# A change to a kernel

A Trainium2 kernel in raw Bass. Each change is traced through the code before it is run; then its result is given, and at the end why.

## The inputs

The reference program's inputs, by name, type and shape:

~~~text
L0_attn_x: float32 [4, 512, 256]
L0_attn_wq_codes: float32 [256, 2048]
L0_attn_wq_scales: float32 [8, 2048]
L0_attn_bq: float32 [2048]
L0_attn_wk_codes: float32 [256, 2048]
L0_attn_wk_scales: float32 [8, 2048]
L0_attn_bk: float32 [2048]
L0_attn_wv_codes: float32 [256, 2048]
L0_attn_wv_scales: float32 [8, 2048]
L0_attn_bv: float32 [2048]
L0_attn_wo_codes: float32 [2048, 256]
L0_attn_wo_scales: float32 [64, 256]
L0_attn_bo: float32 [256]
L0_ffn_W: float32 [256, 256]
L0_ffn_gate_w: float32 [8, 256]
L0_ffn_A: float32 [8, 16, 256]
L0_ffn_B: float32 [8, 256, 16]
L0_c: float32 [4, 256]
L0_wmod: float32 [256, 1536]
~~~

## The kernel

This version passes the check below. Parts that the changes do not touch are left out, as marked.

~~~python
import concourse.bass as bass
from concourse import mybir
from contextlib import ExitStack
def kernel_body(
    nc: bass.Bass,
    x: bass.AP,
    wq_codes: bass.AP,
    wq_scales: bass.AP,
    bq: bass.AP,
    wk_codes: bass.AP,
    wk_scales: bass.AP,
    bk: bass.AP,
    wv_codes: bass.AP,
    wv_scales: bass.AP,
    bv: bass.AP,
    wo_codes: bass.AP,
    wo_scales: bass.AP,
    bo: bass.AP,
    ffn_w: bass.AP,
    gate_w: bass.AP,
    lora_a: bass.AP,
    lora_b: bass.AP,
# ... lines 23 to 25 left out
):
    f32 = mybir.dt.float32
    f32r = mybir.dt.float32r
    ALU = mybir.AluOpType
    ACT = mybir.ActivationFunctionType
    AX = mybir.AxisListType
    B, S, D = x.shape
    FEAT = wq_codes.shape[1]
    HD = 128
    P = 128
    PAIRS = FEAT // (2 * HD)
    PW = 2 * HD
    DC = D // P
    QT = S // P
    BLK = D // wq_scales.shape[0]
    NB = P // BLK
    SPB = 2
    SPP = SPB * B
    EXP, RANK = lora_a.shape[0], lora_a.shape[1]
    ER = EXP * RANK
    O = ffn_w.shape[0]
    LORA_ALPHA = 16.0
    EPS = 1e-5
    MODS = wmod.shape[1] // P
    SA, CA, GA, SB, CB, GB = (DC * i for i in range(6))
    NT = B * QT
    SCORE_SCALE = float(HD) ** -0.5
    assert D == 256 and S == 512 and ER == P and B == 4
    with ExitStack() as ctx:
        def sb(name, shape, dt=f32):
            return ctx.enter_context(nc.sbuf_tensor(name, shape, dt))
        def sem(name):
            return ctx.enter_context(nc.semaphore(name))
        ident = sb("ident", [P, P])
        x_nat = sb("x_nat", [P, NT, D])
        hT_hi = sb("hT_hi", [P, DC, B * S], f32r)
        hT_lo = sb("hT_lo", [P, DC, B * S], f32r)
        hT32 = sb("hT32", [P, 2, S])
# ... lines 64 to 66 left out
        w_hi = {m: sb(f"w{m}_hi", [P, 2, PW], f32r) for m in "qkvo"}
        w_lo = {m: sb(f"w{m}_lo", [P, 2, PW], f32r) for m in "qkvo"}
        stage = sb("stage", [P, 8, 2 * PW])
        def staged(i):
            return {m: stage[:, i + 2 * "qkvo".index(m)].rearrange("p (c n) -> p c n", c=2) for m in "qkvo"}
        codes, scales = staged(0), staged(1)
        w32 = scales
# ... lines 74 to 79 left out
        G = P // 32
# ... lines 81 to 94 left out
        NH = FEAT // P
        VECS = 3 * NH
# ... lines 97 to 103 left out
        modT = sb("modT", [P, MODS, B])
# ... lines 105 to 112 left out
        ones = sb("ones", [P, 1, 1])
        one = ones[:, 0]
# ... lines 115 to 136 left out
        GROUPS = ((0, 1, 2), (3,))
        GT = 3 * QT
# ... lines 139 to 144 left out
        wmat = scratch[:, 5 * GT * EXP:5 * GT * EXP + NT * EXP].rearrange("p (t e) -> p t e", e=EXP)
        def bank(name):
            return ctx.enter_context(nc.psum_tensor(name, [P, S], f32))
        score_ps = [bank(f"score{i}") for i in range(QT)]
        qv_ps, ky_ps = bank("qv"), bank("ky")
        o_ps = [bank("o"), bank("y")]
        y_ps = [o_ps[1], score_ps[3]]
        y_end = [score_ps[2], o_ps[0]]
        end_ps = [*score_ps[0:3], qv_ps]
        f_banks = [*score_ps[0:2], *y_ps, score_ps[2], score_ps[0], o_ps[0], ky_ps]
        ident_0, ident_ok, iota_ok, half_ok = (sem(n) for n in ("ident_0", "ident_ok", "iota_ok", "half_ok"))
        ld_c, c_tr, ld_vec, vec_tr, vec_ok, ld_wmod, ld_wmod2, ld_ffn = (
            sem(n) for n in ("ld_c", "c_tr", "ld_vec", "vec_tr", "vec_ok", "ld_wmod", "ld_wmod2", "ld_ffn"))
        ld_x_first, ld_x1_first, ld_b = sem("ld_x_first"), sem("ld_x1_first"), sem("ld_b")
        ld_x = [sem(f"ld_x{b}") for b in range(B)]
        ld_w = {m: sem(f"ld_w{m}") for m in "qkvo"}
        ld_w_first = {m: sem(f"ld_w{m}_first") for m in "qkvo"}
        ld_rows = {m: sem(f"ld_rows_{m}") for m in "qkv"}
        h0_hi, h1_hi, shift0_ok, z_act_ok = sem("h0_hi"), sem("h1_hi"), sem("shift0_ok"), sem("z_act_ok")
        half_mm, half_hi, half_lo = ({m: sem(f"{m}_half_{n}") for m in "qk"} for n in ("mm", "hi", "lo"))
        rows_zero, block_zero = sem("rows_zero"), sem("block_zero")
        block_ok, rows_mm = sem("block_ok"), {m: sem(f"rows_{m}_mm") for m in "qkv"}
        c_exped, silu_step, mod_mm, mod_ok = (sem(n) for n in ("c_exped", "silu_step", "mod_mm", "mod_ok"))
        mod2_mm, guard_step, guard_ok, gate_tr, gate_ev, gate_kept, ld_ga, ld_gb = (
            sem(n) for n in ("mod2_mm", "guard_step", "guard_ok", "gate_tr", "gate_ev", "gate_kept", "ld_ga", "ld_gb"))
        bo_mm, bo_ok, bv_zero, ld_bo, bv_ok, ga_bo_ok = (sem(n) for n in ("bo_mm", "bo_ok", "bv_zero", "ld_bo", "bv_ok", "ga_bo_ok"))
        zb_ok, shift_ok, zin_ok, hb_hi = sem("zb_ok"), sem("shift_ok"), sem("zin_ok"), sem("hb_hi")
        end_tr, end_hi_ok, p_lo_dve = sem("end_tr"), sem("end_hi_ok"), sem("p_lo_dve")
        dense_mm, neg_ok = sem("dense_mm"), sem("neg_ok")
        xb_ok = [sem(f"xb_ok{b}") for b in range(B)]
        silu_ok = sem("silu_ok")
        bias_ok = sem("bias_ok")
        ffn_tr, ffn_ev = sem("ffn_tr"), sem("ffn_ev")
        ln_step, ln_var, ln_rstd, z_ok = (sem(n) for n in ("ln_step", "ln_var", "ln_rstd", "z_ok"))
        h_tr, h_ev, h_hi, h_lo = (sem(n) for n in ("h_tr", "h_ev", "h_hi", "h_lo"))
        w_prod = {m: sem(f"w{m}_prod") for m in "qkvo"}
        wq_scaled = sem("wq_scaled")
        w_hi_ok = {m: sem(f"w{m}_hi_ok") for m in "qkvo"}
# ... lines 183 to 196 left out
        gate_dram = nc.dram_tensor("gate_rows", (B, 2, D), f32, kind="Internal").ap()
        mod_cols = wmod.rearrange("(c p) n -> p c n", p=P)
        CODES = dict(q=wq_codes, k=wk_codes, v=wv_codes, o=wo_codes)
        SCALES = dict(q=wq_scales, k=wk_scales, v=wv_scales, o=wo_scales)
        LDW = 16 * 3
        LDW_FIRST = 16 * 5
        INPUT_AT = {1: 2, 3: 3}
        INPUT_BANKS = {0: score_ps[2:4], 1: o_ps, 2: o_ps, 3: (o_ps[0], ky_ps)}
        def batch_of(s):
            return (s % SPP) // SPB
        def tokens(b):
            return slice(b * S, (b + 1) * S)
        def ag_view(b, u):
            return (qv_ps if b else y_ps[0], ky_ps)[u][:, 0:2 * (ER + EXP)].rearrange("p (t n) -> p t n", t=2)
        def v_view(bank):
            return bank[:, :].rearrange("p (t f) -> p t f", t=2)
        def hwT_bank(b):
            return qv_ps
        MOVED = 16 * G * G
        def landed(p, s):
            return MOVED * (SPP // 2) * p + MOVED * (s // 2 + 1)
        def flat(v):
            return v.rearrange("p i k q -> p (i k q)")
        def turned(par, kt):
            return pT32[:, par, :, :, kt, :].rearrange("p a i q -> p i a q")
        def load_weights(queue, m, p):
# ... lines 223 to 230 left out
            cols = CODES[m].rearrange("(c p) f -> p c f", p=P)
            queue.dma_start(codes[m][:, :, :], cols[:, :, bass.ds(PW * p, PW)]).then_inc(ld_w[m], 16)
            for c in range(DC):
                start = PW * p + c * NB * FEAT
                src = bass.AP(SCALES[m].tensor, start, [[FEAT, NB], [0, BLK], [1, PW]])
                queue.dma_start(scales[m][:, c], src).then_inc(ld_w[m], 16)
        def load_first(queue, m):
            if m == "o":
                rows = CODES[m].rearrange("(h p) d -> p h d", p=P)[:, 0:2]
            else:
                rows = CODES[m].rearrange("(c p) f -> p c f", p=P)[:, :, 0:PW]
            queue.dma_start(codes[m][:, :, :], rows).then_inc(ld_w_first[m], 16)
            if m == "o":
                for a in range(NB):
                    src = bass.AP(SCALES[m].tensor, a * D, [[0, BLK], [NB * D, 2], [1, PW]])
                    queue.dma_start(scales[m][BLK * a:BLK * (a + 1)], src).then_inc(ld_w_first[m], 16)
        def load_rows(queue, m):
            src = bass.AP(SCALES[m].tensor, 0, [[FEAT, NB], [NB * FEAT, 2], [1, PW]])
            queue.wait_ge(rows_zero, 1 + "kqv".index(m))
            queue.dma_start(scale_rows[m][0:NB], src).then_inc(ld_rows[m], 16)
        def first_scales(m):
            return {"q": o_ps[0], "k": o_ps[1], "v": score_ps[1]}[m][:, :].rearrange("p (c n) -> p c n", c=2)
        mod_banks = (ky_ps, qv_ps)
        half_banks = dict(q=(qv_ps, o_ps[0]), k=(ky_ps, o_ps[1]))
        def half_tokens(u):
            return slice(u * S // 2, (u + 1) * S // 2)
        def split(t, kt):
            return t[:, kt].rearrange("p (i a q) -> p i a q", i=QT, a=G)
# ... lines 259 to 266 left out
            def load_x(b):
                sp.dma_start(x_nat[:, b * QT:(b + 1) * QT], x[b].rearrange("(p t) d -> p t d", p=P)).then_inc(ld_x[b], 16)
# ... lines 269 to 278 left out
            def pair(p, first=False, last=False):
                for s in range(SPP - 1 if last else SPP):
                    n = SPP * p + s
                    par = s % 2
                    sp.wait_ge(pB_ok, QT * (n + 1))
                    for a in range(G):
                        for g in range(G):
                            sp.dma_start(flat(pT32[32 * g:32 * (g + 1), par, a]),
                                         flat(pB[32 * a:32 * (a + 1), par, g])).then_inc(p_land[par], 16)
# ... lines 288 to 297 left out
        def _(pool):
# ... lines 299 to 303 left out
            pool.memset(minus_half[:, :], -0.5).then_inc(half_ok, 1)
            pool.memset(ones[:, :, :], 1.0).then_inc(half_ok, 1)
            pool.memset(minus_one[:, :], -1.0).then_inc(half_ok, 1)
            for e in range(EXP):
                pool.memset(iota8[:, :, e:e + 1], float(e)).then_inc(iota_ok, 1)
            pool.wait_ge(half_ok, 3)
            def inverse_std(i):
                pool.wait_ge(ln_var, i + 1)
                if 0 < i < 2 * B - 1:
                    pool.tensor_tensor(mv[:, i % B, :, 0], mv[:, i % B, :, 0], minus_one[:, :].to_broadcast([P, QT]),
                                       ALU.mult).then_inc(neg_ok, 1)
                pool.tensor_tensor(rstd[:, i % B], var_eps[:, i % B], minus_half[:, :].to_broadcast([P, QT]),
                                   ALU.pow).then_inc(ln_rstd, 1)
                if 0 < i < 2 * B - 1:
                    pool.wait_ge(ln_rstd, i + 1)
                    pool.wait_ge(neg_ok, i)
                    pool.tensor_tensor(shift[:, i % B], rstd[:, i % B], mv[:, i % B, :, 0], ALU.mult).then_inc(shift_ok, 1)
            def product(m, p):
                if isinstance(p, int) and p == 0:
                    pool.wait_ge(ld_w_first[m], LDW_FIRST)
                else:
                    pool.wait_ge(ld_w[m], LDW * p)
                if m == "q":
                    pool.wait_ge(wq_scaled, p)
                pool.tensor_tensor(w32[m][:, :, :], codes[m][:, :, :], scales[m][:, :, :], ALU.mult).then_inc(w_prod[m], 1)
            def parts(m, p, j):
                if m == "v":
                    cut, done = (slice(None), slice(None), slice(None)), p
                elif m == "o":
                    cut, done = (slice(None), j, slice(None)), 2 * p + j
                else:
                    cut, done = (slice(None), slice(None), slice(j * HD, (j + 1) * HD)), 2 * p + j
                pool.wait_ge(w_prod[m], p + 1)
                pool.tensor_tensor(w_hi[m][cut], w32[m][cut], one[:, 0:1].to_broadcast([P, PW]) if m == "o" else ones[:, 0:1].to_broadcast([P, 2, HD if m in "qk" else PW]), ALU.mult).then_inc(w_hi_ok[m], 1)
                pool.wait_ge(w_hi_ok[m], done + 1)
                pool.tensor_tensor(w_lo[m][cut], w32[m][cut], w_hi[m][cut].bitcast(f32), ALU.subtract).then_inc(w_ok[m], 1)
            def input_lo(b):
                for c in range(DC):
                    if b == 1 and c == 0:
                        pool.wait_ge(h_hi, 2)
                    elif b == 1:
                        pool.wait_ge(h1_hi, 1)
                    else:
                        pool.wait_ge(hb_hi, DC * (b - 2) + c + 1)
                    pool.tensor_tensor(hT_lo[:, c, tokens(b)], hT32[:, c], hT_hi[:, c, tokens(b)].bitcast(f32),
                                       ALU.subtract).then_inc(h_lo, 1)
            def prob_low(n, par, kts=range(QT)):
                for kt in kts:
                    pool.wait_ge(p_hi_ok, QT * n + kt + 1)
                    pool.tensor_tensor(split(pT_lo, kt), turned(par, kt), split(pT_hi, kt).bitcast(f32),
                                       ALU.subtract).then_inc(p_lo_ok, 1)
            inverse_std(0)
            parts("k", 0, 0)
            parts("q", 0, 0)
            parts("q", 0, 1)
            inverse_std(1)
            parts("v", 0, 0)
            parts("k", 0, 1)
            def gate(b):
                pool.wait_ge(y_ok, QT * (SPP * (PAIRS - 1) + SPB * (b + 1)))
                pool.wait_ge(ld_ga, 16)
                pool.tensor_tensor(y_acc[:, b * QT:(b + 1) * QT], y_acc[:, b * QT:(b + 1) * QT],
                                   ga_row[:, b:b + 1].to_broadcast([P, QT, D]), ALU.mult).then_inc(yg_ok[b], 1)
            def add_gated_bo(b):
                pool.wait_ge(ld_ga, 16)
                pool.wait_ge(bo_ok, 1)
                if b >= 2:
                    pool.wait_ge(xb_ok[b - 2], 1)
                pool.tensor_tensor(ga_bo[:, b % 2], ga_row[:, b], bo_row[:, :], ALU.mult).then_inc(ga_bo_ok, 1)
                pool.wait_ge(ga_bo_ok, b + 1)
                pool.tensor_tensor(x_nat[:, b * QT:(b + 1) * QT], x_nat[:, b * QT:(b + 1) * QT],
                                   ga_bo[:, b % 2:b % 2 + 1].to_broadcast([P, QT, D]), ALU.add).then_inc(xb_ok[b], 1)
            def times_gb(b):
                pool.wait_ge(ffn_ev, 2)
                pool.wait_ge(ld_gb, 16)
                pool.tensor_tensor(w_gb[b], wT[:, :, :], gb_row[:, b:b + 1].to_broadcast([P, DC, O]), ALU.mult).then_inc(wg_ok[b], 1)
                pool.tensor_tensor(b_gb[b], bT[:, :], gb_row[:, b], ALU.mult).then_inc(wg_ok[b], 1)
            def pair(p, first=False, last=False):
                for s in range(SPP):
# ... lines 383 to 393 left out
                    elif not last:
# ... lines 395 to 402 left out
                        elif s > 5:
                            if s == 7:
                                pool.wait_ge(w_hi_ok["v"], p + 2)
                                pool.tensor_tensor(w_lo["v"][:, :, :], w32["v"][:, :, :], w_hi["v"][:, :, :].bitcast(f32),
                                                   ALU.subtract).then_inc(w_ok["v"], 1)
# ... lines 408 to 440 left out
            N = SPP * PAIRS
            def weighted_rows(b):
                g = (0, 0, 0, 1)[b]
                pool.wait_ge(wmat_ok, g + 1)
                rows = lora[b].rearrange("p t (e r) -> p (t e) r", e=EXP)
                weights = wmat[:, b * QT:(b + 1) * QT].rearrange("p t e -> p (t e)")
                pool.tensor_tensor(rows, rows, weights.unsqueeze(2).to_broadcast([P, QT * EXP, RANK]), ALU.mult).then_inc(hw_ok, 1)
            inverse_std(B + 1)
            gate(2)
            pool.wait_ge(yg_ok[2], 1)
            pool.wait_ge(xb_ok[2], 1)
            rows = slice(2 * QT, 3 * QT)
            pool.tensor_tensor(x_nat[:, rows], y_acc[:, rows], x_nat[:, rows], ALU.add).then_inc(x1_ok, 1)
            inverse_std(B + 2)
            inverse_std(B + 3)
# ... lines 456 to 458 left out
        def _(act):
# ... lines 460 to 468 left out
            def scale_codes(p):
                act.wait_ge(ld_w["q"], LDW * p)
                act.wait_ge(w_prod["q"], p)
                act.activation(codes["q"][:, :, :], codes["q"][:, :, :], ACT.Copy, scale=SCORE_SCALE).then_inc(wq_scaled, 1)
            def modulation_out(c):
                act.wait_ge(mod_mm, c + 1)
                act.activation(modT[:, SA + c], mod_banks[c][:, 0:B], ACT.Copy).then_inc(mod_ok, 1)
                act.activation(modT[:, CA + c], mod_banks[c][:, B:2 * B], ACT.Copy, bias=1.0).then_inc(mod_ok, 1)
                act.wait_ge(mod_ok, 2 * (c + 1))
            def input_high(b, c, bank):
                act.wait_ge(h_tr, DC * b + c + 1)
                if b:
                    act.wait_ge(h_lo, DC * (b - 1) + c + 1)
                act.activation(hT32[:, c], bank[:, :], ACT.Identity, bias=modT[:, SA + c, b:b + 1],
                               scale=modT[:, CA + c, b:b + 1]).then_inc(h_ev, 1)
            act.wait_ge(shift0_ok, 1)
            act.activation(z[:, 0, QT - 1], x_nat[:, QT - 1], ACT.Identity, bias=shift[:, 0, QT - 1:QT],
                           scale=rstd[:, 0, QT - 1:QT]).then_inc(z_act_ok, 1)
            for c in range(DC):
                modulation_out(c)
                input_high(0, c, score_ps[2 + c])
            act.wait_ge(h_ev, 2)
            act.activation(hT_hi[:, 1, tokens(0)], hT32[:, 1], ACT.Copy).then_inc(h0_hi, 1)
            act.wait_ge(vec_tr, 1)
            act.activation(vecT[:, NH:VECS], score_ps[0][:, NH:VECS], ACT.Copy).then_inc(vec_ok, 1)
            act.activation(vecT[:, 0:NH], score_ps[0][:, 0:NH], ACT.Copy, scale=SCORE_SCALE).then_inc(vec_ok, 1)
            act.wait_ge(vec_ok, 2)
            act.activation(bias_now[:, 0:2], bias[:, 0:2, 0:2], ACT.Copy).then_inc(bias_ok, 1)
            act.wait_ge(bias_ok, 1)
            def q_high(count, j):
                act.wait_ge(q_mm, count)
                act.activation(q_hi[:, :], qv_ps[:, :], ACT.Identity, bias=bias_now[:, 0, j:j + 1]).then_inc(q_hi_ok, 1)
            def k_high(count, j):
                act.wait_ge(k_mm, count)
                act.activation(k_hi[:, :], ky_ps[:, :], ACT.Identity, bias=bias_now[:, 1, j:j + 1]).then_inc(k_hi_ok, 1)
            def v_out(count, par, half, bank=qv_ps):
                act.wait_ge(v_mm, count)
                act.activation(v_hi[:, par, 2 * half:2 * half + 2, :], v_view(bank), ACT.Copy).then_inc(v_hi_ok, 1)
            def o_high(count, bank=o_ps[0]):
                act.wait_ge(o_mm, count)
                act.activation(o_hi[:, :], bank[:, :], ACT.Copy).then_inc(o_hi_ok, 1)
            def prob_high(par, have, to=pT_hi):
                act.wait_ge(p_land[par], have)
                for kt in range(QT):
                    act.activation(split(to, kt), turned(par, kt), ACT.Copy).then_inc(p_hi_ok, 1)
            def mod_columns(first, count):
                return o_ps[1][:, first * B:(first + count) * B].rearrange("p (j b) -> p j b", b=B)
            def normalise(b, tiles):
                act.wait_ge(shift_ok, b)
                if b >= 2:
                    act.wait_ge(h_tr, DC * (b - 1))
                for t in tiles:
                    act.activation(z[:, b % 2, t], x_nat[:, b * QT + t], ACT.Identity, bias=shift[:, b, t:t + 1],
                                   scale=rstd[:, b, t:t + 1]).then_inc(zin_ok, 1)
            def input_cast(b, c):
                act.wait_ge(h_ev, DC * b + c + 1)
                act.activation(hT_hi[:, c, tokens(b)], hT32[:, c], ACT.Copy).then_inc(hb_hi, 1)
            def ffn_normalise(b):
                act.wait_ge(shift_ok, B + b)
                for t in range(QT):
                    act.activation(z_2[:, t] if b == 2 else z[:, b % 2, t], x_nat[:, b * QT + t], ACT.Identity, bias=shift[:, b, t:t + 1],
                                   scale=rstd[:, b, t:t + 1]).then_inc(zb_ok, 1)
            def ffn_input_out(b, c, bank):
                act.wait_ge(z2_tr, DC * b + (c + 1 if b else DC))
                act.activation(h2T[b][:, c], bank[:, :], ACT.Identity, bias=modT[:, SB + c, b:b + 1],
                               scale=modT[:, CB + c, b:b + 1]).then_inc(z2_ev, 1)
            def lora_out(b):
                for u in range(2):
                    act.wait_ge(ag_mm, 2 * b + u + 1)
                    t = b * QT + 2 * u
                    act.activation(lora[b][:, 2 * u:2 * u + 2], ag_view(b, u)[:, :, 0:ER], ACT.Copy).then_inc(ag_ev, 1)
                    act.activation(logit[:, t:t + 2], ag_view(b, u)[:, :, ER:ER + EXP], ACT.Copy).then_inc(ag_ev, 1)
            def half_high(m, u):
                act.wait_ge((half_mm[m], {"q": q_mm, "k": k_mm}[m])[u], 1)
                act.activation({"q": q_hi, "k": k_hi}[m][:, half_tokens(u)], half_banks[m][u][:, 0:S // 2], ACT.Identity,
                               bias=bias_now[:, "qk".index(m), 0:1]).then_inc((half_hi[m], {"q": q_hi_ok, "k": k_hi_ok}[m])[u], 1)
            for m in "kq":
                for u in range(2):
                    half_high(m, u)
            normalise(1, range(3))
            def pair(p, first=False, last=False):
                for s in range(SPP):
# ... lines 551 to 561 left out
                    if first and s == 6:
                        act.wait_ge(gate_tr, 1)
                        act.activation(ga_row[0:B, 0:2], o_ps[0][0:B, :].rearrange("b (h d) -> b h d", h=2), ACT.Copy).then_inc(gate_ev, 1)
                        act.wait_ge(gate_ev, 1)
                        act.dma_start(gate_dram, ga_row[0:B, 0:2]).then_inc(gate_kept, 16)
# ... lines 567 to 570 left out
                    if last and s == 2:
                        act.wait_ge(ld_ga, 16)
                        act.wait_ge(bo_mm, 1)
                        act.activation(bo_row[:, :], ky_ps[:, 0:D], ACT.Copy).then_inc(bo_ok, 1)
                    if last and s == 3:
                        act.wait_ge(ffn_tr, 1)
                        act.wait_ge(w_ok["o"], 2 * PAIRS)
                        act.wait_ge(bv_ok, 2 * PAIRS)
                        act.activation(wT[:, :, :], ky_ps[:, :].rearrange("p (c o) -> p c o", c=DC), ACT.Copy).then_inc(ffn_ev, 1)
                    if last and s == 4:
                        act.wait_ge(ffn_tr, 2)
                        act.activation(bT[:, :], o_ps[0][:, 0:O], ACT.Copy).then_inc(ffn_ev, 1)
                        act.wait_ge(ffn_tr, 3)
                        act.activation(agT[:, :, :], ky_ps[:, 0:DC * (ER + EXP)].rearrange("p (c o) -> p c o", c=DC),
                                       ACT.Copy).then_inc(ffn_ev, 1)
                    if s == SPP - 1 and not last:
                        act.wait_ge(w_prod["v"], p + 2)
                        act.activation(w_hi["v"][:, :, :], w32["v"][:, :, :], ACT.Copy).then_inc(w_hi_ok["v"], 1)
                    for i in range(QT):
                        if start and i == QT - 1:
# ... lines 591 to 608 left out
                    if not end:
# ... lines 610 to 623 left out
                        if start:
                            for c in range(DC):
                                input_high(1, c, INPUT_BANKS[1][c])
                            act.wait_ge(h_ev, DC + 2)
                            act.activation(hT_hi[:, 1, tokens(1)], hT32[:, 1], ACT.Copy).then_inc(h1_hi, 1)
                    if first and s == 1:
                        act.wait_ge(mod2_mm, 1)
                        act.activation(modT[:, GA:CB], mod_columns(0, CB - GA), ACT.Copy).then_inc(mod_ok, 1)
                        act.activation(modT[:, CB:GB], mod_columns(CB - GA, DC), ACT.Copy, bias=1.0).then_inc(mod_ok, 1)
                        act.activation(modT[:, GB:GB + DC], mod_columns(GB - GA, DC), ACT.Copy).then_inc(mod_ok, 1)
                    if not start:
                        prob_high((s - 1) % 2, landed(p, s - 1), end_hi[:, 0] if end else pT_hi)
                    if s == SPP - 2 and not last:
                        act.wait_ge(k_hi_ok, n + 2)
                        act.activation(bias_now[:, :], bias[:, 0:2, bass.ds(2 * p + 2, 2)], ACT.Copy).then_inc(bias_ok, 1)
                        act.wait_ge(bias_ok, p + 2)
                    if not last and s < 4:
# ... lines 641 to 660 left out
            N = SPP * PAIRS
            def odds(g):
                act.wait_ge(margin_ok, g + 1)
                gt = QT * len(GROUPS[g])
                act.activation(top[:, 4, 0:gt], top[:, 3, 0:gt], ACT.Exp).then_inc(e2_ok, 1)
            def weighted_lora_out(b):
                act.wait_ge(hw_tr, b + 1)
                act.activation(hwT[b], hwT_bank(b)[:, :], ACT.Copy).then_inc(hwT_ok, 1)
            def ffn_input_high(b):
                for c in range(DC):
                    ffn_input_out(b, c, (qv_ps, ky_ps)[c])
            for kt in range(QT):
                act.wait_ge(end_tr, kt + 1)
                act.activation(end_hi[:, 1, kt], end_ps[kt][:, :], ACT.Copy).then_inc(end_hi_ok, 1)
            o_high(N - 1, ky_ps)
            ffn_normalise(1)
# ... lines 677 to 692 left out
        def _(dve):
# ... lines 694 to 697 left out
            dve.wait_ge(block_zero, 1)
            dve.tensor_copy(block_rows[0:NB], ident[0:NB, 0:NB].unsqueeze(2).to_broadcast([NB, NB, BLK])).then_inc(block_ok, 1)
            dve.wait_ge(c_exped, 1)
            dve.tensor_scalar(c_exp[:, :], c_exp[:, :], 1.0, None, ALU.add).then_inc(silu_step, 1)
            dve.wait_ge(silu_step, 1)
            dve.reciprocal(c_exp[:, :], c_exp[:, :]).then_inc(silu_step, 1)
            dve.wait_ge(silu_step, 2)
            dve.tensor_tensor(c_silu[:, :], c_exp[:, :], qv_ps[:, 0:B * DC], ALU.mult).then_inc(silu_ok, 1)
            steps = [0]
            def link(ins):
                steps[0] += 1
                ins.then_inc(ln_step, 1)
                dve.wait_ge(ln_step, steps[0])
            def row_statistics(b, t):
                dve.bn_stats(stats[:, b, t], x_nat[:, b * QT + t]).then_inc(ln_step, 1)
                steps[0] += 1
            def aggregate(b):
                dve.wait_ge(ln_step, steps[0])
                for t in range(QT):
                    dve.bn_aggr(mv[:, b, t], stats[:, b, t]).then_inc(ln_step, 1)
                steps[0] += QT
            def add_eps(b):
                dve.wait_ge(ln_step, steps[0])
                dve.tensor_scalar(var_eps[:, b], mv[:, b, :, 1], EPS, None, ALU.add).then_inc(ln_var, 1)
            def variances(b):
                aggregate(b)
                add_eps(b)
            def statistics(b):
                for t in range(QT):
                    row_statistics(b, t)
                variances(b)
            def normalise(i, tiles=range(QT)):
                b = i % B
                dve.wait_ge(ln_rstd, i + 1)
                for t in tiles:
                    dve.scalar_tensor_tensor(out=z[:, b % 2, t], in0=x_nat[:, b * QT + t], scalar=mv[:, b, t, 0:1],
                                             in1=rstd[:, b, t:t + 1].to_broadcast([P, D]), op0=ALU.subtract,
                                             op1=ALU.mult).then_inc(z_ok, 1)
            def input_hi(b, c):
                dve.wait_ge(h_ev, DC * b + c + 1)
                dve.tensor_copy(hT_hi[:, c, tokens(b)], hT32[:, c]).then_inc(h_hi, 1)
            def input_lo(b, c):
                if c:
                    dve.wait_ge(h0_hi, 1)
                else:
                    dve.wait_ge(h_hi, 1)
                dve.tensor_tensor(hT_lo[:, c, tokens(b)], hT32[:, c], hT_hi[:, c, tokens(b)].bitcast(f32),
                                  ALU.subtract).then_inc(h_lo, 1)
            def magnitude_guard(part):
                v = modT[:, :, :].rearrange("p (t k) b -> p t k b", t=2)[:, :, GA:GA + DC]
                tmp = [guard[:, i] for i in range(2)]
                if part == 0:
                    dve.wait_ge(mod_ok, 7)
                    dve.tensor_scalar(tmp[0], v, -1.0, None, ALU.mult).then_inc(guard_step, 1)
                elif part == 1:
                    dve.wait_ge(guard_step, 1)
                    dve.scalar_tensor_tensor(out=tmp[0], in0=tmp[0], scalar=0.25, in1=v, op0=ALU.max, op1=ALU.max).then_inc(guard_step, 1)
                elif part == 2:
                    dve.tensor_scalar(tmp[1], v, 0.0, 2.0, ALU.is_ge, ALU.mult).then_inc(guard_step, 1)
                else:
                    dve.wait_ge(guard_step, 3)
                    dve.scalar_tensor_tensor(out=v, in0=tmp[1], scalar=-1.0, in1=tmp[0], op0=ALU.add,
                                             op1=ALU.mult).then_inc(guard_ok, 1)
            for t in range(QT):
                if t % 2 == 0:
                    dve.wait_ge((ld_x_first, ld_x[0])[t // 2], 16)
                row_statistics(0, t)
            variances(0)
            dve.wait_ge(ln_rstd, 1)
            dve.scalar_tensor_tensor(out=shift[:, 0], in0=mv[:, 0, :, 0], scalar=-1.0, in1=rstd[:, 0], op0=ALU.mult,
                                     op1=ALU.mult).then_inc(shift0_ok, 1)
            normalise(0, range(QT - 1))
            def first_product(m):
                dve.wait_ge(ld_w_first[m], 16)
                dve.wait_ge(rows_mm[m], 1)
                dve.scalar_tensor_tensor(out=w32[m][:, :, :], in0=codes[m][:, :, :], scalar=SCORE_SCALE if m == "q" else 1.0,
                                         in1=first_scales(m), op0=ALU.mult, op1=ALU.mult).then_inc(w_prod[m], 1)
            first_product("k")
            first_product("q")
            dve.wait_ge(ld_x1_first, 16)
            row_statistics(1, 0)
            row_statistics(1, 1)
            input_hi(0, 0)
            input_lo(0, 0)
            input_lo(0, 1)
            dve.wait_ge(ld_x[1], 16)
            row_statistics(1, 2)
            row_statistics(1, 3)
            variances(1)
            dve.wait_ge(vec_ok, 2)
            def half_low(m, u):
                dve.wait_ge((half_hi[m], {"q": q_hi_ok, "k": k_hi_ok}[m])[u], 1)
                hi, lo = {"q": (q_hi, q_lo), "k": (k_hi, k_lo)}[m]
                dve.scalar_tensor_tensor(out=lo[:, half_tokens(u)], in0=half_banks[m][u][:, 0:S // 2],
                                         scalar=bias[:, "qk".index(m), 0:1], in1=hi[:, half_tokens(u)].bitcast(f32), op0=ALU.add,
                                         op1=ALU.subtract).then_inc((half_lo[m], {"q": q_ok, "k": k_ok}[m])[u], 1)
            def q_low(count, head):
                dve.wait_ge(q_hi_ok, count)
                dve.scalar_tensor_tensor(out=q_lo[:, :], in0=qv_ps[:, :], scalar=bias[:, 0, head], in1=q_hi[:, :].bitcast(f32),
                                         op0=ALU.add, op1=ALU.subtract).then_inc(q_ok, 1)
            def k_low(count, head):
                dve.wait_ge(k_hi_ok, count)
                dve.scalar_tensor_tensor(out=k_lo[:, :], in0=ky_ps[:, :], scalar=bias[:, 1, head], in1=k_hi[:, :].bitcast(f32),
                                         op0=ALU.add, op1=ALU.subtract).then_inc(k_ok, 1)
            def v_low(count, par, half, bank=qv_ps):
                dve.wait_ge(v_hi_ok, count)
                tiles = slice(2 * half, 2 * half + 2)
                dve.tensor_tensor(v_lo[:, par, tiles], v_view(bank), v_hi[:, par, tiles].bitcast(f32),
                                  ALU.subtract).then_inc(v_lo_ok, 1)
            def o_low(count, bank=o_ps[0]):
                dve.wait_ge(o_hi_ok, count)
                dve.tensor_tensor(o_lo[:, :], bank[:, :], o_hi[:, :].bitcast(f32), ALU.subtract).then_inc(o_ok, 1)
            def bv_through_wo(p, heads=range(2)):
                dve.wait_ge(w_prod["o"], p + 1)
                for j in heads:
                    bv_j = bias[:, 2, bass.ds(2 * p + j, 1)]
                    if isinstance(p, int) and p == 0 and j == 0:
                        dve.wait_ge(ld_bo, 16)
                    else:
                        dve.wait_ge(bv_ok, 2 * p + j)
                    dve.scalar_tensor_tensor(out=bv_wo, in0=w32["o"][:, j], scalar=bv_j, in1=bv_wo,
                                             op0=ALU.mult, op1=ALU.add).then_inc(bv_ok, 1)
            def y_view(t, banks):
                return banks[t // 2][:, (t % 2) * D:(t % 2 + 1) * D]
            def y_add(n, b, ring, fresh, banks=y_ps, tiles=range(QT)):
                dve.wait_ge(inv_ok, n + 1)
                for t in tiles:
                    if t % 2 == 0:
                        dve.wait_ge(y_mm, DC * n + t // 2 + 1)
                    rows = y_acc[:, b * QT + t]
                    if fresh:
                        dve.tensor_scalar(rows, y_view(t, banks), inv_sum[:, ring, t:t + 1], None, ALU.mult).then_inc(y_ok, 1)
                    else:
                        dve.scalar_tensor_tensor(out=rows, in0=y_view(t, banks), scalar=inv_sum[:, ring, t:t + 1], in1=rows,
                                                 op0=ALU.mult, op1=ALU.add).then_inc(y_ok, 1)
            half_low("k", 0)
            half_low("k", 1)
# ... lines 835 to 837 left out
            def head_slice(p, s):
                if s < 0:
                    h = 2 * p + s
                elif s >= SPP:
                    h = 2 * p + 2
                else:
                    h = 2 * p + s % 2
                return bass.ds(h, 1)
            def gate(b):
                dve.wait_ge(ld_ga, 16)
                dve.wait_ge(y_ok, QT * (SPP * (PAIRS - 1) + SPB * (b + 1)))
                dve.tensor_tensor(y_acc[:, b * QT:(b + 1) * QT], y_acc[:, b * QT:(b + 1) * QT],
                                  ga_row[:, b:b + 1].to_broadcast([P, QT, D]), ALU.mult).then_inc(yg_ok[b], 1)
            def attended(b):
                dve.wait_ge(yg_ok[b], 1)
                dve.wait_ge(xb_ok[b], 1)
                rows = slice(b * QT, (b + 1) * QT)
                dve.tensor_tensor(x_nat[:, rows], y_acc[:, rows], x_nat[:, rows], ALU.add).then_inc(x1_ok, 1)
                dve.wait_ge(x1_ok, b + 1)
            def prob_low(n, par, kts):
                for kt in kts:
                    dve.wait_ge(p_hi_ok, QT * n + kt + 1)
                    dve.tensor_tensor(split(end_lo[:, 0], kt), turned(par, kt), split(end_hi[:, 0], kt).bitcast(f32),
                                      ALU.subtract).then_inc(p_lo_dve, 1)
# ... lines 862 to 866 left out
                    def maximum(i):
                        dve.wait_ge(s_mm, QT * n + i + 1)
                        dve.tensor_reduce(neg_max[:, i:i + 1], score_ps[i][:, :], AX.X, ALU.max,
                                          negate=True).then_inc(max_ok, 1)
                    def inverse():
                        dve.wait_ge(exp_ok, QT * (n + 1))
                        dve.reciprocal(inv_sum[:, s % 4], row_sum[:, s % 2]).then_inc(inv_ok, 1)
                    def turn(i):
                        dve.wait_ge(exp_ok, QT * n + i + 1)
                        if i == 0 and not early:
                            dve.wait_ge(p_land[s % 2], landed(p, s - 2))
                        if i == QT - 1 and not early:
                            dve.wait_ge(p_lo_ok, QT * (n - 1))
                        dve.transpose(pB[:, s % 2, :, i].rearrange("p g k q -> p k g q"),
                                      prob[:, i].rearrange("p (k g q) -> p k g q", k=QT, g=G)).then_inc(pB_ok, 1)
# ... lines 882 to 949 left out
            N = SPP * PAIRS
            chained = [0]
            def chain(ins):
                chained[0] += 1
                ins.then_inc(router_step, 1)
                dve.wait_ge(router_step, chained[0])
            def wide(v):
                return v.unsqueeze(2).to_broadcast([P, v.shape[1], EXP])
            def router(g):
# ... lines 959 to 962 left out
                def row(i):
                    return top[:, i, 0:gt]
                def first_greatest(src, most, hot):
                    chain(dve.tensor_reduce(most, src, AX.X, ALU.max))
                    chain(dve.tensor_tensor(cand_, src, wide(most), ALU.is_equal))
                    chain(dve.scalar_tensor_tensor(out=cand_, in0=cand_, scalar=-float(EXP), in1=iota_,
                                                   op0=ALU.mult, op1=ALU.add))
                    chain(dve.tensor_reduce(row(7), cand_, AX.X, ALU.min))
                    chain(dve.tensor_tensor(hot, cand_, wide(row(7)), ALU.is_equal))
# ... lines 972 to 984 left out
                chain(dve.tensor_tensor(hot2_, hot2_, wide(row(6)), ALU.mult))
                dve.tensor_tensor(wmat[:, tiles], hot1_, hot2_, ALU.add).then_inc(wmat_ok, 1)
            def residual(b):
                for i in range(2 * b, 2 * b + 2):
                    dve.wait_ge(f_mm, i + 1)
                    dve.tensor_tensor(x_nat[:, 2 * i:2 * i + 2], f_banks[i][:, :].rearrange("p (t d) -> p t d", t=2),
                                      x_nat[:, 2 * i:2 * i + 2], ALU.add).then_inc(res_ok, 1)
            dve.wait_ge(iota_ok, EXP)
            def end_low(kt):
                dve.wait_ge(end_hi_ok, kt + 1)
                dve.tensor_tensor(end_lo[:, 1, kt], end_ps[kt][:, :], end_hi[:, 1, kt].bitcast(f32), ALU.subtract).then_inc(p_lo_dve, 1)
# ... lines 996 to 1018 left out
        def _(pe):
            def three(dst, a, b_, first, last):
                (a_hi, a_lo), (b_hi, b_lo) = a, b_
                pe.matmul(dst, a_hi, b_hi, start=first, stop=False)
                pe.matmul(dst, a_hi, b_lo, start=False, stop=False)
                return pe.matmul(dst, a_lo, b_hi, start=False, stop=last)
            def keep_busy(count, bank):
                for i in range(count):
                    pe.transpose(bank[:, (i % QT) * P:(i % QT + 1) * P], ident[:, :], ident[:, :])
# ... lines 1028 to 1032 left out
            def spread_rows(m):
                pe.wait_ge(block_ok, 1)
                pe.wait_ge(ld_rows[m], 16)
                for c in range(2):
                    ins = pe.matmul(first_scales(m)[:, c], block_rows[:, :, :].rearrange("a b q -> a (b q)"), scale_rows[m][:, c],
                                    start=True, stop=True)
                ins.then_inc(rows_mm[m], 1)
# ... lines 1040 to 1042 left out
            for t in (0, 3, 1, 2):
                if t < QT - 1:
                    pe.wait_ge(z_ok, t + 1)
                else:
                    pe.wait_ge(z_act_ok, 1)
                for u in range(DC):
                    ins = pe.transpose(INPUT_BANKS[0][u][:, t * P:(t + 1) * P], z[:, 0, t, u * P:(u + 1) * P], ident[:, :])
# ... lines 1050 to 1060 left out
            def transpose_input(b):
                pe.wait_ge(zin_ok, QT * b)
                banks = INPUT_BANKS[b]
                for c in range(DC):
                    for t in range(QT):
                        ins = pe.transpose(banks[c][:, t * P:(t + 1) * P], z[:, b % 2, t, c * P:(c + 1) * P], ident[:, :])
                    ins.then_inc(h_tr, 1)
# ... lines 1068 to 1070 left out
            def project_halves(m, mm):
                if m == "k":
                    order = [(c, u) for c in range(DC) for u in range(2)]
                else:
                    order = [(c, u) for u in range(2) for c in range(DC)]
                for c, u in order:
                    pe.wait_ge(h_lo, c + 1)
                    cut = (slice(None), c, slice(0, HD))
                    ins = three(half_banks[m][u][:, 0:S // 2], (w_hi[m][cut], w_lo[m][cut]),
                                (hT_hi[:, c, half_tokens(u)], hT_lo[:, c, half_tokens(u)]), c == 0, c == DC - 1)
                    if c == DC - 1:
                        ins.then_inc((half_mm[m], mm)[u], 1)
            def project(dst, m, j, b):
                for c in range(DC):
                    cut = (slice(None), c, slice(j * HD, (j + 1) * HD))
                    ins = three(dst[:, :], (w_hi[m][cut], w_lo[m][cut]),
                                (hT_hi[:, c, tokens(b)], hT_lo[:, c, tokens(b)]), c == 0, c == DC - 1)
                return ins
            def project_v(b, half, bank=qv_ps, tiles=range(2)):
                for t in tiles:
                    first = b * S + (2 * half + t) * P
                    for c in range(DC):
                        cut = (slice(None), c, slice(first, first + P))
                        ins = three(bank[:, t * PW:(t + 1) * PW], (hT_hi[cut], hT_lo[cut]),
                                    (w_hi["v"][:, c], w_lo["v"][:, c]), c == 0, c == DC - 1)
                return ins
# ... lines 1097 to 1104 left out
            def weighted(n, vpar, j):
                for kt in range(QT):
                    pe.wait_ge(p_lo_ok, QT * n + kt + 1)
                    cut = (slice(None), vpar, kt, slice(j * HD, (j + 1) * HD))
                    ins = three(o_ps[0][:, :], (v_hi[cut], v_lo[cut]), (pT_hi[:, kt], pT_lo[:, kt]), kt == 0, kt == QT - 1)
                ins.then_inc(o_mm, 1)
            def weighted_end(j, bank):
                for kt in range(QT):
                    pe.wait_ge(p_lo_dve, QT * j + kt + 1)
                    cut = (slice(None), (B - 1) % 2, kt, slice(j * HD, (j + 1) * HD))
                    ins = three(bank[:, :], (v_hi[cut], v_lo[cut]), (end_hi[:, j, kt], end_lo[:, j, kt]), kt == 0, kt == QT - 1)
                ins.then_inc(o_mm, 1)
            def end_transposes():
                pe.wait_ge(exp_ok, QT * SPP * PAIRS)
                pe.wait_ge(ag_ev, QT)
                pe.wait_ge(v_lo_ok, SPP * PAIRS)
                for kt in range(QT):
                    for i in range(QT):
                        ins = pe.transpose(end_ps[kt][:, i * P:(i + 1) * P], prob[:, i, kt * P:(kt + 1) * P], ident[:, :])
                    ins.then_inc(end_tr, 1)
            def out_project(t, j, banks=y_ps):
                cut = (slice(None), slice(t * P, (t + 1) * P))
                ins = three(banks[t // 2][:, (t % 2) * D:(t % 2 + 1) * D], (o_hi[cut], o_lo[cut]),
                            (w_hi["o"][:, j], w_lo["o"][:, j]), True, True)
                if t % 2:
                    ins.then_inc(y_mm, 1)
            def modulation_columns(part):
                for j in range(2 * part, 2 * part + 2):
                    for c in range(DC):
                        ins = pe.matmul(o_ps[1][:, j * B:(j + 1) * B], wmod_2[:, c, j * P:(j + 1) * P], silu[:, c],
                                        start=(c == 0), stop=(c == DC - 1))
                return ins
            def gate_rows(bank):
                for i, m in enumerate((GA, GA + 1, GB, GB + 1)):
                    ins = pe.transpose(bank[0:B, i * P:(i + 1) * P], modT[:, m, :], ident[:, :])
                return ins
            def bo_everywhere():
                pe.wait_ge(bv_ok, 2 * PAIRS)
                pe.matmul(ky_ps[:, 0:D], one[:, 0:1].to_broadcast([P, P]), bv_wo, start=True, stop=True).then_inc(bo_mm, 1)
            def ffn_dense_weights():
                pe.wait_ge(ld_ffn, 16 * 3)
                for c in range(DC):
                    for r in range(O // P):
                        ins = pe.transpose(ky_ps[:, c * O + r * P:c * O + (r + 1) * P], w_raw[:, r, c * P:(c + 1) * P], ident[:, :])
                ins.then_inc(ffn_tr, 1)
            def ffn_router_weights():
                for c in range(DC):
                    at = c * (ER + EXP)
                    pe.transpose(ky_ps[:, at:at + ER], a_raw[:, c * P:(c + 1) * P], ident[:, :])
                    ins = pe.transpose(ky_ps[:, at + ER:at + ER + EXP], g_raw[:, c * P:(c + 1) * P], ident[0:EXP, 0:EXP])
                ins.then_inc(ffn_tr, 1)
            def ffn_lora_weights():
                pe.wait_ge(ld_b, 16 * (O // P))
                for r in range(O // P):
                    ins = pe.transpose(o_ps[0][:, r * P:(r + 1) * P], b_raw[:, r].rearrange("p e r -> p (e r)"), ident[:, :])
                ins.then_inc(ffn_tr, 1)
# ... lines 1161 to 1173 left out
            def lora_rows(b):
                pe.wait_ge(z2_ev, DC * (b + 1))
                for t in range(QT):
                    for c in range(DC):
                        ins = pe.matmul(ag_view(b, t // 2)[:, t % 2], h2T[b][:, c, t * P:(t + 1) * P], agT[:, c],
                                        start=(c == 0), stop=(c == DC - 1))
                    if t % 2:
                        ins.then_inc(ag_mm, 1)
            def f_tile(b, k):
                return f_banks[2 * b + k // 2][:, (k % 2) * D:(k % 2 + 1) * D]
            def dense(b, half, tiles=None):
                pe.wait_ge(wg_ok[b], 2)
                for k in tiles or range(2 * half, 2 * half + 2):
                    for c in range(DC):
                        ins = pe.matmul(f_tile(b, k), h2T[b][:, c, k * P:(k + 1) * P], w_gb[b][:, c],
                                        start=(c == 0 and k % 2 == 0), stop=False)
                ins.then_inc(dense_mm, 1)
            def lora_transpose(b):
                pe.wait_ge(hw_ok, b + 1)
                if b:
                    pe.wait_ge(hwT_ok, b)
                for t in range(QT):
                    ins = pe.transpose(hwT_bank(b)[:, t * P:(t + 1) * P], lora[b][:, t], ident[:, :])
                ins.then_inc(hw_tr, 1)
            def lora_add(b):
                pe.wait_ge(hwT_ok, b + 1)
                for k in range(QT):
                    ins = pe.matmul(f_tile(b, k), hwT[b][:, k * P:(k + 1) * P], b_gb[b], start=False, stop=(k % 2 == 1))
                    if k % 2:
                        ins.then_inc(f_mm, 1)
# ... lines 1204 to 1324 left out
            N = SPP * PAIRS
# ... lines 1326 to 1362 left out
_INS = ["L0_attn_x", "L0_attn_wq_codes", "L0_attn_wq_scales", "L0_attn_bq", "L0_attn_wk_codes", "L0_attn_wk_scales",
        "L0_attn_bk", "L0_attn_wv_codes", "L0_attn_wv_scales", "L0_attn_bv", "L0_attn_wo_codes", "L0_attn_wo_scales",
        "L0_attn_bo", "L0_ffn_W", "L0_ffn_gate_w", "L0_ffn_A", "L0_ffn_B", "L0_c", "L0_wmod"]
_OUTS = [((4, 512, 256), "float32")]
def kernel(**inputs):
# ... lines 1368 to 1373 left out
    for name in _INS:
        a = _np.ascontiguousarray(inputs[name])
        arrays[f"in_{name}_dram"] = a
        args.append(nc.dram_tensor(f"in_{name}_dram", a.shape, _mybir.dt.from_np(a.dtype), kind="ExternalInput").ap())
    for i, (shape, dtype) in enumerate(_OUTS):
        dt = _mybir.dt.from_np(_np.dtype(dtype))
        args.append(nc.dram_tensor(f"out_{i}_dram", shape, dt, kind="ExternalOutput").ap())
# ... lines 1381 to 1385 left out
~~~

## The check

Each version is built for the chip and then run in the instruction-level simulator with its race detector on. The run must end, and the outputs must be finite and agree with the reference within bounds. A version can fail by a data race, a semaphore race, a deadlock, NaN or inf, wrong values, a read of memory that it has not written, or a refusal by the build. The simulator fills memory that was never written with NaN and refuses most reads of bytes that still belong to an earlier tile. The race detector takes semaphore waits and drains, with what follows from them, as order. Queue order serves between TensorE's matmuls and transposes, except in the row-tile case below; on another engine it does not order a compute instruction's write after an earlier compute instruction's read, whatever the distance. It also counts as data races, when nothing orders them, two engines on one PSUM bank and 32-partition quadrant, reads included; two matmuls from different row tiles of one tiling mode into one bank and quadrant; and two Pool instructions in which different Q7 cores both read or both write the same 16 partitions, the cores being counted from each operand's start partition. A wait on an engine's compute instruction covers its earlier compute instructions. Most reads of SBUF or PSUM bytes last written under another tensor's name are refused, padding included.

## Change 1, to the kernel above

~~~diff
--- before.py
+++ after.py
@@ -160,7 +160,7 @@
         ld_w = {m: sem(f"ld_w{m}") for m in "qkvo"}
         ld_w_first = {m: sem(f"ld_w{m}_first") for m in "qkvo"}
         ld_rows = {m: sem(f"ld_rows_{m}") for m in "qkv"}
-        h0_hi, h1_hi, shift0_ok, z_act_ok = sem("h0_hi"), sem("h1_hi"), sem("shift0_ok"), sem("z_act_ok")
+        h1_hi, shift0_ok, z_act_ok = sem("h1_hi"), sem("shift0_ok"), sem("z_act_ok")
         half_mm, half_hi, half_lo = ({m: sem(f"{m}_half_{n}") for m in "qk"} for n in ("mm", "hi", "lo"))
         rows_zero, block_zero = sem("rows_zero"), sem("block_zero")
         block_ok, rows_mm = sem("block_ok"), {m: sem(f"rows_{m}_mm") for m in "qkv"}
@@ -334,13 +334,17 @@
                 else:
                     cut, done = (slice(None), slice(None), slice(j * HD, (j + 1) * HD)), 2 * p + j
                 pool.wait_ge(w_prod[m], p + 1)
-                pool.tensor_tensor(w_hi[m][cut], w32[m][cut], one[:, 0:1].to_broadcast([P, PW]) if m == "o" else ones[:, 0:1].to_broadcast([P, 2, HD if m in "qk" else PW]), ALU.mult).then_inc(w_hi_ok[m], 1)
+                first_q = m == "q" and isinstance(p, int) and p == 0
+                if not (first_q and j == 1):
+                    pool.tensor_tensor(w_hi[m][cut], w32[m][cut], one[:, 0:1].to_broadcast([P, PW]) if m == "o" else ones[:, 0:1].to_broadcast([P, 2, HD if m in "qk" else PW]), ALU.mult).then_inc(w_hi_ok[m], 1)
                 pool.wait_ge(w_hi_ok[m], done + 1)
+                if first_q:
+                    pool.wait_ge(h_lo, j + 1)
                 pool.tensor_tensor(w_lo[m][cut], w32[m][cut], w_hi[m][cut].bitcast(f32), ALU.subtract).then_inc(w_ok[m], 1)
             def input_lo(b):
                 for c in range(DC):
                     if b == 1 and c == 0:
-                        pool.wait_ge(h_hi, 2)
+                        pool.wait_ge(h_hi, 3)
                     elif b == 1:
                         pool.wait_ge(h1_hi, 1)
                     else:
@@ -487,14 +491,15 @@
             for c in range(DC):
                 modulation_out(c)
                 input_high(0, c, score_ps[2 + c])
-            act.wait_ge(h_ev, 2)
-            act.activation(hT_hi[:, 1, tokens(0)], hT32[:, 1], ACT.Copy).then_inc(h0_hi, 1)
             act.wait_ge(vec_tr, 1)
             act.activation(vecT[:, NH:VECS], score_ps[0][:, NH:VECS], ACT.Copy).then_inc(vec_ok, 1)
             act.activation(vecT[:, 0:NH], score_ps[0][:, 0:NH], ACT.Copy, scale=SCORE_SCALE).then_inc(vec_ok, 1)
             act.wait_ge(vec_ok, 2)
             act.activation(bias_now[:, 0:2], bias[:, 0:2, 0:2], ACT.Copy).then_inc(bias_ok, 1)
             act.wait_ge(bias_ok, 1)
+            act.wait_ge(w_prod["q"], 1)
+            act.wait_ge(w_hi_ok["q"], 1)
+            act.activation(w_hi["q"][:, :, HD:2 * HD], w32["q"][:, :, HD:2 * HD], ACT.Copy).then_inc(w_hi_ok["q"], 1)
             def q_high(count, j):
                 act.wait_ge(q_mm, count)
                 act.activation(q_hi[:, :], qv_ps[:, :], ACT.Identity, bias=bias_now[:, 0, j:j + 1]).then_inc(q_hi_ok, 1)
@@ -737,10 +742,7 @@
                 dve.wait_ge(h_ev, DC * b + c + 1)
                 dve.tensor_copy(hT_hi[:, c, tokens(b)], hT32[:, c]).then_inc(h_hi, 1)
             def input_lo(b, c):
-                if c:
-                    dve.wait_ge(h0_hi, 1)
-                else:
-                    dve.wait_ge(h_hi, 1)
+                dve.wait_ge(h_hi, c + 1)
                 dve.tensor_tensor(hT_lo[:, c, tokens(b)], hT32[:, c], hT_hi[:, c, tokens(b)].bitcast(f32),
                                   ALU.subtract).then_inc(h_lo, 1)
             def magnitude_guard(part):
@@ -779,6 +781,7 @@
             row_statistics(1, 1)
             input_hi(0, 0)
             input_lo(0, 0)
+            input_hi(0, 1)
             input_lo(0, 1)
             dve.wait_ge(ld_x[1], 16)
             row_statistics(1, 2)
~~~

### Trace

1. The hunks, in order.
- The semaphore `h0_hi` is dropped from the declarations.
- Pool `parts("q", 0, 1)` no longer writes `w_hi["q"]`. Both `parts("q", 0, j)` gain `pool.wait_ge(h_lo, j + 1)` before the subtraction into `w_lo["q"]`.
- Pool `input_lo(1)` for c = 0 waits for `h_hi` at 3, where it was 2.
- ScalarE loses its self wait `h_ev` ≥ 2 and the cast of `hT32[:, 1]` into `hT_hi[:, 1, tokens(0)]`. It gains, after `bias_ok`, waits on `w_prod["q"]` and `w_hi_ok["q"]` and a Copy from `w32["q"][:, :, 128:256]` into `w_hi["q"]`.
- VectorE `input_lo(b, c)` waits `h_hi` ≥ c + 1 for both c.
- VectorE gains `input_hi(0, 1)` between `input_lo(0, 0)` and `input_lo(0, 1)`.

2. Does `h_hi` still count correctly? The prologue on VectorE now gives:
- `input_hi(0, 0)`: waits `h_ev` ≥ 1, `h_hi` becomes 1.
- `input_lo(0, 0)`: waits `h_hi` ≥ 1, `h_lo` becomes 1.
- `input_hi(0, 1)`: waits `h_ev` ≥ 2, `h_hi` becomes 2.
- `input_lo(0, 1)`: waits `h_hi` ≥ 2, `h_lo` becomes 2.

The old Pool wait for 2 meant the second increment, which was the batch 1, c = 0 cast. That is now the third, and `pool.wait_ge(h_hi, 3)` matches it. The c = 1 half of batch 1 still comes from ScalarE through `h1_hi`. Batches 2 and 3 use `hb_hi`, which is untouched.

3. Who writes `hT_hi[:, 1, tokens(0)]` before its readers? VectorE's `tensor_copy` does. Its own subtraction waits on the completion count 2, as needed, since the Trainium skill (VectorE perf modes) says the per-op DRAIN does not make a same-engine read-after-write safe. TensorE reads it only after `pe.wait_ge(h_lo, c + 1)` with c = 1, and `h_lo` = 2 comes from the subtraction after that wait.

4. Can `hT32` be overwritten too soon? ScalarE's `input_high(1, c)` waits `h_lo` ≥ c + 1. For c = 0 that covers `input_hi(0, 0)` and `input_lo(0, 0)`. For c = 1 it covers `input_hi(0, 1)` and `input_lo(0, 1)`, both readers of `hT32[:, 1]`. The removed self wait `h_ev` ≥ 2 also ordered ScalarE's write of `hT32[:, 1]` before its own later ones. That order now runs through VectorE's `h_ev` ≥ 2 and the `h_lo` wait, so the write after write is still ordered.

5. Did the old chain through `h0_hi` protect PSUM? `mod_banks[1]` is `qv_ps`, read by `modulation_out(1)` before `input_high(0, 1)`, and `project_halves("q")` writes it. Through `project_halves("k")` TensorE has waited `h_lo` ≥ 2, if k runs first, and in any case its own c = 1 wait does not precede its first write. The printed consumer loop is `for m in "kq"`, which fits k first. With k first, `h_lo` = 2 implies `h_ev` = 2, so both modulation copies out of `qv_ps` and the reads of `score_ps[2]` and `score_ps[3]` are finished. For `ky_ps`, the wait `h_lo` ≥ 1 implies `h_ev` = 1, after `modulation_out(0)`. `o_ps[0]`, holding `first_scales("q")`, was read by `first_product("q")`, and `w_prod["q"]` stands behind every `w_ok["q"]`. Nothing ordered by the removed cast is lost, because its strongest content was `h_ev` ≥ 2.

6. Values of `w_hi_ok["q"]`. `parts("q", 0, 0)`: `done` = 0, Pool writes columns 0:128 and makes it 1, then waits ≥ 1. ScalarE waits ≥ 1, then its Copy makes it 2. `parts("q", 0, 1)`: `done` = 1, the write is skipped, and Pool waits ≥ 2. Could two increments meet one wait? The ScalarE increment is issued only after Pool's has landed, and Pool's next one for q belongs to p ≥ 1, issued after Pool has seen 2. For p = 1, `done + 1` is 3 and 4, still right. `first_q` is false for a loop value and for p ≥ 1, so those calls keep their write.

7. Is the new Copy legal and of the same value? Input is float32 SBUF `[P, 2, 128]`, output an f32r SBUF slice of the same shape. The passing code uses the same form for `w_hi["v"]`. `w32["q"]` is written by `first_product("q")` on VectorE, and `act.wait_ge(w_prod["q"], 1)` orders it. Whatever rounding ScalarE applies, `w_lo` is formed from the stored `w_hi`, so high plus low remains the weight.

8. Can a later write hit `w32["q"]` or `w_hi["q"]` while ScalarE uses it? Pool's subtraction for j = 1 waits for count 2, so everything Pool does later, `product("q", 1)` included, follows the Copy. `w32` is `scales`, refilled by `load_weights`, whose waits are left out. A wait on `w_ok["q"]` = 2 there would carry the Copy's completion through Pool; the exact line cannot be seen. TensorE's use of the second half behind `w_ok["q"]` is carried the same way.

9. Do the new Pool waits on `h_lo` close a cycle? Pool needs `h_lo` ≥ 1 in `parts("q", 0, 0)`. VectorE needs `ln_rstd` ≥ 1 (`inverse_std(0)`, earlier on Pool), the first products (DMA and `rows_mm`), `ld_x1_first`, and `h_ev` ≥ 1. ScalarE gives `h_ev` before reaching the new waits. None of these needs Pool's q parts. For `h_lo` ≥ 2 the chain is `h_ev` ≥ 2, then `h_hi` ≥ 2 inside VectorE, also free of them.

10. Does ScalarE's new position close one? Pool's count 2 now needs ScalarE past `vec_tr`. ScalarE's wait for `w_hi_ok["q"]` ≥ 1 is met before Pool's `h_lo` wait, since the increment precedes it. A cycle would arise if TensorE did the vector transposes after waiting for `w_ok["q"]` = 2, or for anything else that Pool signals only after its count 2. Those TensorE lines are left out. ScalarE's first projection reads, `half_high`, follow `vec_tr` in its queue, and the transposes are prologue work, so such an order is not suggested. `inverse_std(1)` now comes later, yet `ln_var` = 2 on VectorE needs only x loads and the steps above. ScalarE's `normalise(1)` waits `shift_ok` after the Copy, so it does not hold back Pool.

11. Is `h_lo` still free of competing increments? Pool's own increments start after `h_hi` ≥ 3, which VectorE gives after `input_lo(0, 1)` in its queue, and Pool has itself waited `h_lo` ≥ 2. The waits for 1 and 2 can be met only by VectorE.

12. Forecast. The riskiest new access is ScalarE's write of `w_hi["q"][:, :, HD:2 * HD]` from `w32["q"]`. It is closed before by `act.wait_ge(w_prod["q"], 1)` and after by Pool's `pool.wait_ge(w_hi_ok[m], done + 1)` with the value 2. The remaining doubt is in unseen lines: a leftover use of `h0_hi`, or the place of `vec_tr`. A pass is expected.

Verdict before the run: it passes the check (chance of passing: 89 in 100).

### Result

The version passed the check.

## Why change 1 passed

A near version failed with a data race:

~~~text
PsumBankConflict: PSUM bank conflict (core 0): Activation READ(score2) and the earlier DVE READ(score2) both use PSUM bank 2, partitions 0-31, and nothing orders them: the earlier instruction is DVE instruction #26 and engine Activation is only synchronized with DVE instructions through #21.
[cut]
~~~

From that version to this one:

~~~diff
--- before.py
+++ after.py
@@ -161,5 +161,5 @@
         ld_w_first = {m: sem(f"ld_w{m}_first") for m in "qkvo"}
         ld_rows = {m: sem(f"ld_rows_{m}") for m in "qkv"}
-        h0_hi, h1_hi, shift0_ok, z_act_ok = sem("h0_hi"), sem("h1_hi"), sem("shift0_ok"), sem("z_act_ok")
+        h1_hi, shift0_ok, z_act_ok = sem("h1_hi"), sem("shift0_ok"), sem("z_act_ok")
         half_mm, half_hi, half_lo = ({m: sem(f"{m}_half_{n}") for m in "qk"} for n in ("mm", "hi", "lo"))
         rows_zero, block_zero = sem("rows_zero"), sem("block_zero")
@@ -345,5 +345,5 @@
                 for c in range(DC):
                     if b == 1 and c == 0:
-                        pool.wait_ge(h_hi, 1)
+                        pool.wait_ge(h_hi, 3)
                     elif b == 1:
                         pool.wait_ge(h1_hi, 1)
@@ -742,12 +742,6 @@
                 dve.wait_ge(h_ev, DC * b + c + 1)
                 dve.tensor_copy(hT_hi[:, c, tokens(b)], hT32[:, c]).then_inc(h_hi, 1)
-            def first_input_hi(c):
-                dve.wait_ge(h_tr, c + 1)
-                dve.wait_ge(mod_ok, 2 * (c + 1))
-                dve.tensor_scalar(hT_hi[:, c, tokens(0)], INPUT_BANKS[0][c][:, :], modT[:, CA + c, 0:1], modT[:, SA + c, 0:1],
-                                  ALU.mult, ALU.add).then_inc(h0_hi, 1)
             def input_lo(b, c):
-                dve.wait_ge(h0_hi, c + 1)
-                dve.wait_ge(h_ev, c + 1)
+                dve.wait_ge(h_hi, c + 1)
                 dve.tensor_tensor(hT_lo[:, c, tokens(b)], hT32[:, c], hT_hi[:, c, tokens(b)].bitcast(f32),
                                   ALU.subtract).then_inc(h_lo, 1)
@@ -786,7 +780,7 @@
             row_statistics(1, 0)
             row_statistics(1, 1)
-            first_input_hi(0)
+            input_hi(0, 0)
             input_lo(0, 0)
-            first_input_hi(1)
+            input_hi(0, 1)
             input_lo(0, 1)
             dve.wait_ge(ld_x[1], 16)
~~~

The cast of the first input could most easily have broken when it moved from ScalarE to VectorE. `input_hi(0, 1)` takes its data from `hT32[:, c]` in SBUF, behind `dve.wait_ge(h_ev, DC * b + c + 1)`, here `h_ev` ≥ 2. Only ScalarE's `input_high(0, c, score_ps[2 + c])` reads the input banks at this point, and `hT32` is reused only behind `h_lo`.

The near version let VectorE cast straight from PSUM: `first_input_hi` read `INPUT_BANKS[0][c][:, :]` after `h_tr` and `mod_ok`. ScalarE's `input_high` reads the same bank after the same kind of waits, so both readers were released together. The message names the bank, a DVE read of score2 (#26) and an Activation read of it. The likely pair is `first_input_hi(0)` and `input_high(0, 0, score_ps[2])`. Activation was synchronized with DVE only through #21.

The deciding rule is in the message and the skill page on PSUM: two engines on one bank and quadrant conflict, reads against reads included. The page reports the collision on trn2 too, with wrong data; the near version on a chip: not run.

The counts follow the move. Batch 1's first cast is the third `h_hi`, matching `pool.wait_ge(h_hi, 3)`. For the q weights, `w_hi_ok["q"]` goes 1 on Pool, then 2 on ScalarE, before Pool's second subtraction.

The trace in hindsight. The forecast was right. Steps 2 to 4 decided it: the new cast waits for `h_ev`, reads `hT32`, and `h_lo` guards the reuse. The trace never set VectorE's SBUF source against ScalarE's bank read, the contrast the near run exposes; step 5 only lists the bank reads as finished. Steps 5, 8, 9 and 10 leaned on left-out TensorE, load or modulation lines, and step 10's place of `vec_tr` was a guess. The pass settles in the simulator the doubts about a leftover `h0_hi`, the `vec_tr` order and the refill of `scales`.

To carry over. When a cast moves to another engine, check whether its source is the SBUF copy or the PSUM bank that the first engine still reads; a shared producer wait does not order two readers of one bank. Recount every wait on the semaphore that gains the increment.
